# A change to a kernel

A Trainium2 kernel in raw Bass. Each change is traced through the code before it is run; then its result is given, and at the end why.

## The inputs

From the reference program:

~~~python
kernel_name = 'mk_gnn_resnorm_d2_gnn_r64_2f5480'
~~~

The reference program's inputs, by name, type and shape:

~~~text
x: float32 [50000, 128]
src: int32 [12500]
dst: int32 [12500]
edge_attr_128: float32 [12500, 128]
edge_type_8: int32 [12500]
L0_gnn_W_node: float32 [128, 128]
L0_gnn_b_node: float32 [128]
L0_gnn_W_edge: float32 [128, 128]
L0_gnn_b_edge: float32 [128]
L0_gnn_W_msg: float32 [128, 128]
L0_gnn_b_msg: float32 [128]
L1_gnn_W: float32 [2, 8, 128, 128]
L1_gnn_att_q: float32 [2, 128, 1]
L1_gnn_att_k: float32 [2, 128, 1]
L1_gnn_bias: float32 [2, 128]
~~~

## The kernel

This version passes the check below. Parts that the changes do not touch are left out, as marked.

~~~python
from contextlib import ExitStack
import concourse.bass as bass
from concourse import mybir
ALU = mybir.AluOpType
ACT = mybir.ActivationFunctionType
AX = mybir.AxisListType
F32 = mybir.dt.float32
BF16 = mybir.dt.bfloat16
I32 = mybir.dt.int32
U8 = mybir.dt.uint8
P = 128
EPS = 1e-5
SLOPE = 0.2
BIG = 1.0e30
SKIP = 1.0e6
G = 7
class Tally:
    def __init__(self, eng, sem):
        self.eng, self.sem, self.n = eng, sem, 0
    def of(self, ins):
        ins.then_inc(self.sem, 1)
        self.n += 1
        return ins
    def wait(self, n=None):
        self.eng.wait_ge(self.sem, self.n if n is None else n)
    def step(self, ins):
        self.of(ins)
        self.wait()
def graph_layers(nc, x, src, dst, ea, typ, w_node, b_node, w_edge, b_edge, w_msg, b_msg, w_rel, att_q,
                 att_k, bias, out):
    N, D = x.shape
    E = src.shape[0]
    R = w_rel.shape[1]
    TL = -(-E // P)
    NG = TL // G
    EP = P * TL
    QF, LAST = E // P, E % P
    GD = G * D
    HALVES = ((0, 512), (512, GD))
    SL = TL
    SC = SL // 2
    assert SL == 2 * SC
    FULL, REST = E // SL, E % SL
    assert D == P and TL % G == 0 and NG % 2 == 0 and QF == TL - 1 and 0 < LAST < P
    assert FULL == P - 1 and 0 < REST < SL
    BR = 10
    BC = N // P // BR
    BREM = N - BC * BR * P
    assert BREM <= P and (N // P) % BR == 0
    SLOTS = 3
    SQ = 4
    K_A = 3
    LT = NG - 1
    K_H = [K_A + LT, K_A + LT + 1 + 13]
    K_M = [K_H[0] + 1, K_H[1] + 3]
    K_E = [K_H[1], BC + 1]
    END = NG * (R - 1)
    TURN = [0] + [5 * g - 1 - max(0, g - NG + 3) for g in range(1, NG)]
    HA = 8
    N0 = (TURN[HA - 1] + 4, TURN[NG - 1] + 4)
    PIECES = 8
    STORE = [n + PIECES - 1 for n in N0]
    SUMS = [STORE[0] + o for o in (5, 8, 12, 16, 20, 23, 27, 30)]
    assert len(SUMS) == HA
    for g in range(HA, NG):
        SUMS.append(max(SUMS[-1] + 4, STORE[1] + 5, (g + 1) * (R - 1) + (4 if g < NG - 1 else 2)))
    SPARE = HA - 1
    SPREAD = [max(STORE[g >= HA], (g + 1) * (R - 1)) for g in range(NG - 1)]
    SPREAD.append(max(STORE[1], SUMS[SPARE]) + 1)
    REFILLS = [g for g in range(NG) if g != SPARE] + [SPARE]
    SLOTS_ALL = SUMS[-1] + 10
    assert STORE[1] < END
    CARRIES = ("keys", "turn", "turn", "max", None, "sum", "whole", None)
    GS = G + G % 2
    W = 2 * BR + 2 * GS
    XD, XS = 2 * BR, 2 * BR + GS
    assert BR % 2 == 0 and SQ % 2 == 0
    assert 0 < K_E[1] - K_M[1] < NG and SUMS[HA] > STORE[1] + 2
    x1_table = nc.dram_tensor("x1_table", (EP, D), F32).ap()
    h1_table = nc.dram_tensor("h1_table", (EP, D), F32).ap()
    typ_rows = nc.dram_tensor("typ_rows", (TL, P), U8).ap()
    same_rows = nc.dram_tensor("same_rows", (TL, P), U8).ap()
    alpha_rows = nc.dram_tensor("alpha_rows", (TL, P), F32).ap()
    with ExitStack() as ctx:
        def sb(name, shape, dt=F32):
            return ctx.enter_context(nc.sbuf_tensor(name, shape, dt))
        def sem(name):
            return ctx.enter_context(nc.semaphore(name))
        xs = sb("xs", [P, TL, D])
        ys = sb("ys", [P, TL, D])
        xd = sb("xd", [P, TL, D])
        work = sb("work", [P, 2, GD])
        stage = sb("stage", [P, SLOTS * BR * D])
        opT = sb("opT", [P, 2, GD])
        typB = sb("typB", [P, 2, GD], U8)
        sameB = sb("sameB", [P, 2, GD], U8)
        wr = sb("wr", [P, R, D])
        q8c = sb("q8c", [P, TL, R])
        q8r = sb("q8r", [TL, R, P])
        mixed = sb("mixed", [P, 2, P])
        identS = sb("identS", [P, P + 1 + R])
        carryF = sb("carryF", [TL, TL])
        carryB = sb("carryB", [TL, TL])
        relu_row = sb("relu_row", [P, 2, P])
        turn = sb("turn", [P, P + 1])
        far = sb("far", [1, TL])
        hotE = sb("hot_edges", [P, TL, R], U8)
        wqk = sb("wqk", [P, 2, 2 * R])
        qk = sb("qk", [P, 2, 2])
        bcol = sb("bcol", [P, 8])
        first = sb("first", [P, 2])
        tail = sb("tail", [P, 1])
        skip = sb("skip", [P, 1])
        keep = sb("keep", [TL, 2])
        epsc = sb("epsc", [P, 1])
        srcI = sb("srcI", [P, TL], I32)
        dstG = sb("dstG", [P, TL], I32)
        outI = sb("outI", [P, TL], I32)
        posI = sb("posI", [P, TL], I32)
        src1 = sb("src1", [P, TL])
        rcpC = sb("rcpC", [P, TL])
        same, nxt, pre, suf, gate, rcp, qR, t0, keyed = (sb("r_" + n, [TL, P]) for n in
                                                          ("same", "next", "pre", "suf", "gate", "rcp", "q", "t0", "keyed"))
        lg_a, fm_a, mx_a = (sb("r_" + n, [P, P]) for n in ("lg", "fm", "m"))
        colbf = sb("colbf", [P, 2, 2, SC + 1], BF16)
        st = sb("st", [P, 2, W, 3])
        sd = sb("sd", [P, 2, W])
        rs = sb("rs", [P, 2, W])
        nm = sb("nm", [P, 2, W])
        b_mean = sb("b_mean", [P, 1])
        junk = sb("junk", [P, SQ, D], U8)
        ps_y = ctx.enter_context(nc.psum_tensor("ps_y", [P, 2, 1024], F32))
        ps_t = ctx.enter_context(nc.psum_tensor("ps_t", [P, 1024], F32))
        ps_k = ctx.enter_context(nc.psum_tensor("ps_k", [P, 512], F32))
        ps_s = ctx.enter_context(nc.psum_tensor("ps_s", [P, 512], F32))
        ident = identS[:, 1:P + 1]
        identW = identS[:, 1:P + 1 + R]
        QW = P + R
        m_node, m_edge = mixed[:, 0, :], mixed[:, 1, :]
        hot = mixed[0:TL].rearrange("p a b -> p (a b)").bitcast(U8).rearrange("p (r e) -> p r e", e=P)
        lg, fm, mx = (a[0:TL, :] for a in (lg_a, fm_a, mx_a))
        lgC, fmC, mxC = (a[:, 0:TL] for a in (lg_a, fm_a, mx_a))
        k8c = opT[:, 1, 0:TL * R].rearrange("p (t r) -> p t r", r=R)
        kcol = opT[:, 1, TL * R:TL * R + TL]
        S0 = 6 * G
        def scr(n, width=1):
            return xd[:, S0 + n:S0 + n + width, :].rearrange("p a b -> p (a b)")
        srcR, typR, dstR, prevR, nextR = (scr(n)[0:TL, :].bitcast(I32) for n in range(5))
        dstS, aboveS, diffS, lowS = (scr(5 + n)[:, 0:SL].bitcast(I32) for n in range(4))
        srcF, dstF, outF = (scr(9 + n)[0:TL, :] for n in range(3))
        w_sm = scr(12, 3).rearrange("p (a b) -> p a b", a=3)
        w_mT = scr(15)
        diags = scr(16, 2)[0:TL, 0:2 * TL]
        spread = scr(18, 2)[0:TL, :]
        typ8, same8 = (scr(21 + n)[0:TL, 0:P // 4].bitcast(U8) for n in range(2))
        ones = scr(55)
        wT = xd[:, S0 + 23:S0 + 23 + 2 * R, :]
        w_all = xd[:, S0 + 23 + 2 * R:S0 + 23 + 4 * R, :]
        srcB = work[:, 0, :].bitcast(I32)
        stepT = work[:, 1, :].bitcast(BF16).rearrange("p (u e) -> p u e", u=2)
        hits = wr[:, 0:4, :].rearrange("p a b -> p (a b)").bitcast(BF16)[:, 0:G * SC].rearrange("p (t c) -> p t c", c=SC)
        def slot(c):
            b = c % SLOTS
            return stage[:, b * BR * D:(b + 1) * BR * D].rearrange("p (r d) -> p r d", d=D)
        def rows_of(c):
            return 1 if c == BC else BR
        def squared(k):
            return SQ if K_H[0] < k <= BC else 0
        def grp(t, g):
            return t[:, g * G:g * G + G, :]
        def cols_of(t, g):
            return grp(t, g).rearrange("p a b -> p (a b)")
        def grpc(t, g):
            return t[:, g * G:g * G + G]
        def masked(n):
            return work[:, n % 3, :] if n % 3 < 2 else opT[:, 0, :]
        def alpha_home(g):
            return cols_of(xs, SPARE if g == NG - 1 else g)
        def scored(t):
            o = t // 3 * 512 + t % 3 * QW
            return ps_t[:, o:o + QW]
        def scored_last(b):
            o = b * 512 + 3 * QW
            return ps_t[:, o:o + (P // 2, P // 2 + R)[b]]
        def back(t):
            return ps_s[:, t * P:(t + 1) * P] if t < 4 else ps_k[:, (t - 4) * P:(t - 3) * P]
        def wide(ap, n):
            return ap.unsqueeze(2).to_broadcast([ap.shape[0], ap.shape[1], n])
        def mid(ap, n):
            return ap.unsqueeze(1).to_broadcast([ap.shape[0], n, ap.shape[1]])
        src_in = sem("src_in"); idx_in = sem("idx_in"); par_in = sem("par_in"); w0_in = sem("w0_in"); w1_in = sem("w1_in")
        ea_in = [sem(f"ea_in{c}") for c in range(NG // 2)]
        flags_out = sem("flags_out"); srcB_in = sem("srcB_in")
        typB_in = [sem(f"typB_in{u}") for u in range(2)]
        sameB_in = [sem(f"sameB_in{u}") for u in range(2)]
        bulk_in = [sem(f"bulk_in{b}") for b in range(SLOTS)]
        bulk_out = [sem(f"bulk_out{b}") for b in range(SLOTS)]
        xs_in = [[sem(f"xs_in{j}{u}") for u in range(2)] for j in range(3)]
        xd_in = [sem(f"xd_in{u}") for u in range(2)]
        tab_out = [[sem(f"tab_out{j}{u}") for u in range(2)] for j in range(2)]
        rows_out = sem("rows_out")
        skips = sem("skips"); consts = sem("consts"); fills = sem("fills")
        src_f = sem("src_f"); src_T = sem("src_T"); src_r = sem("src_r"); flags_f = sem("flags_f")
        dst_f = sem("dst_f"); dst_T = sem("dst_T"); dst_r = sem("dst_r")
        diag_r = sem("diag_r"); diag_p = sem("diag_p"); deg_r = sem("deg_r"); deg_T = sem("deg_T")
        wmT_p = sem("wmT_p"); wmT_s = sem("wmT_s"); wrT_p = sem("wrT_p"); wrT_s = sem("wrT_s")
        bsum_r = sem("bsum_r"); mix_p = sem("mix_p"); mix_s = sem("mix_s"); c_r = sem("c_r")
        wqk_p = sem("wqk_p"); wqk_s = sem("wqk_s"); prol_d = sem("prol_d")
        pro = sem("dve_steps")
        b_sum = sem("b_sum"); b_sd = sem("b_sd"); b_rs = sem("b_rs"); b_norm1 = sem("b_norm1"); b_norm2 = sem("b_norm2")
        b_shift = sem("b_shift"); b_sq = sem("b_sq")
        p_step = sem("p_step"); p_row = sem("p_row"); p_ready = sem("p_ready")
        a_T = sem("a_T"); a_Ts = sem("a_Ts"); a_msg = sem("a_msg"); a_ys = sem("a_ys"); a_scan = sem("a_scan")
        a_norm = sem("a_norm")
        x_sum = sem("x_sum"); x_sd = sem("x_sd"); x_rs = sem("x_rs")
        x_T = sem("x_T"); x_used = sem("x_used")
        f_sum = sem("f_sum"); f_sd = sem("f_sd"); f_rs = sem("f_rs")
        f_rows = [sem(f"f_rows{j}") for j in range(3)]
        f_q = [sem(f"f_q{j}") for j in range(2)]; f_qs = [sem(f"f_qs{j}") for j in range(2)]
        q_T = sem("q_T"); q_used = sem("q_used")
        cy_in = sem("cy_in"); cy_ps = sem("cy_ps")
        w_diff = sem("w_diff")
        m_T = [sem(f"m_T{j}") for j in range(2)]; m_Ts = [sem(f"m_Ts{j}") for j in range(2)]
        m_mask = [sem(f"m_mask{j}") for j in range(2)]; m_used = [sem(f"m_used{j}") for j in range(2)]
        m_ys = [sem(f"m_ys{j}") for j in range(2)]
        k_s = [sem(f"k_s{j}") for j in range(2)]; k_c = [sem(f"k_c{j}") for j in range(2)]
        s_arg = [sem(f"s_arg{j}") for j in range(2)]; s_exp = [sem(f"s_exp{j}") for j in range(2)]
        s_alpha = [sem(f"s_alpha{j}") for j in range(2)]
        al_out = sem("al_out"); al_in = [sem(f"al_in{g}") for g in range(NG)]
        g_mul = [sem(f"g_mul{j}") for j in range(2)]
        g_scan = [sem(f"g_scan{j}") for j in range(2)]; g_act = [sem(f"g_act{j}") for j in range(2)]
        g_T = [sem(f"g_T{j}") for j in range(2)]; last_used = sem("last_used")
        refill = sem("refill")
        x_bulk = x[0:BC * BR * P].rearrange("(p r) d -> p r d", p=P)
        o_bulk = out[0:BC * BR * P].rearrange("(p r) d -> p r d", p=P)
        x1_rows = x1_table.rearrange("(t p) d -> p t d", p=P)
        h1_rows = h1_table.rearrange("(t p) d -> p t d", p=P)
        src_pad = src.unsqueeze(0)
        typ_flat = typ_rows.rearrange("t p -> (t p)").unsqueeze(0)
        same_flat = same_rows.rearrange("t p -> (t p)").unsqueeze(0)
        alpha_flat = alpha_rows.rearrange("t p -> (t p)").unsqueeze(0)
        Q16 = QF // 16 * 16
        BLOCKS = ((0, Q16), (Q16, QF))
        WHOLE = ((0, 112), (112, FULL))
        N_IDX = 4 + 3 + 3 + 3 + 3 + 2
        N_PAR = 15
        block = ctx.enter_context(nc.Block())
        @block.sync
        def _(sp):
            def load_rows(dest, v, s):
                for lo, hi in BLOCKS:
                    sp.dma_start(dest[lo:hi, :], v[lo * P:hi * P].rearrange("(t p) -> t p", p=P)).then_inc(s, 16)
                sp.dma_start(dest[QF:TL, 0:LAST], v[QF * P:E].unsqueeze(0)).then_inc(s, 16)
            def src_spread(g):
                if (g + 1) * GD <= E:
                    sp.dma_start(srcB, src_pad[:, g * GD:(g + 1) * GD].to_broadcast([P, GD])).then_inc(srcB_in, 16)
                    return
                real = E - g * GD
                sp.dma_start(srcB[:, 0:real], src_pad[:, g * GD:E].to_broadcast([P, real])).then_inc(srcB_in, 16)
                sp.dma_start(srcB[:, real:GD], src_pad[:, 0:GD - real].to_broadcast([P, GD - real])).then_inc(srcB_in, 16)
            def same_spread(n):
                g = n % NG
                sp.dma_start(sameB[:, n % 2, :], same_flat[:, g * GD:(g + 1) * GD].to_broadcast([P, GD])).then_inc(sameB_in[n % 2], 16)
            def typ_spread(n):
                g = n % NG
                sp.dma_start(typB[:, n % 2, :], typ_flat[:, g * GD:(g + 1) * GD].to_broadcast([P, GD])).then_inc(typB_in[n % 2], 16)
            def edges(c):
                t0_, t1_ = 2 * c * G, min(2 * (c + 1) * G, QF)
                sp.dma_start(ys[:, t0_:t1_, :], ea[t0_ * P:t1_ * P].rearrange("(t p) d -> p t d", p=P)).then_inc(ea_in[c], 16)
                if t1_ == QF:
                    sp.dma_start(ys[0:LAST, QF, :], ea[QF * P:E]).then_inc(ea_in[c], 16)
                    sp.dma_start(ys[LAST:P, QF, :], ea[0:P - LAST]).then_inc(ea_in[c], 16)
            def bulk_step(k):
                b = (k - 1) % SLOTS
                sp.wait_ge(b_norm2, k)
                sp.dma_start(o_bulk[:, (k - 1) * BR:k * BR, :], slot(b)).then_inc(bulk_out[b], 16)
                if k + SLOTS - 1 > BC:
                    return
                sp.wait_ge(bulk_out[b], 16 * ((k - 1) // SLOTS + 1))
                if k + SLOTS - 1 == BC:
                    sp.dma_start(slot(b)[0:BREM, 0, :], x[BC * BR * P:N]).then_inc(bulk_in[b], 16)
                    return
                c = k + SLOTS - 1
                sp.dma_start(slot(b), x_bulk[:, c * BR:(c + 1) * BR, :]).then_inc(bulk_in[b], 16)
# ... lines 285 to 320 left out
            for g in range(NG + 1):
                if 0 < g < NG - 1:
                    sp.wait_ge(p_step, g + 1)
                    src_spread(g + 1)
                if g % 2 and g // 2 + 2 < NG // 2:
                    edges(g // 2 + 2)
                if g < NG:
# ... lines 328 to 338 left out
            def alpha_store(j, half):
                sp.wait_ge(s_alpha[j], half + 1)
                if half:
                    for g in range(HA):
                        sp.wait_ge(al_in[g], 16 * (j + 1))
                    sp.dma_start(alpha_rows, lg).then_inc(al_out, 16)
                else:
                    sp.dma_start(alpha_rows[0:HA * G, :], lg[0:HA * G, :]).then_inc(al_out, 16)
                sp.wait_ge(al_out, 16 * (2 * j + half + 1))
            def alpha_spread(j, g):
                if g < NG - 1:
                    sp.wait_ge(m_used[j], (g + 1) * (R - 1))
                else:
                    sp.wait_ge(g_mul[j], SPARE + 1)
                sp.dma_start(alpha_home(g), alpha_flat[:, g * GD:(g + 1) * GD].to_broadcast([P, GD])).then_inc(al_in[g], 16)
            def sums_step(j, g):
                sp.wait_ge(g_scan[j], g + 1)
                n = (1 + j) * NG + g + 2
                if n < 3 * NG:
                    same_spread(n)
            def h1_store(g):
                sp.wait_ge(f_rows[1], g + 1)
                sp.dma_start(grp(h1_rows, g), grp(ys, g)).then_inc(tab_out[1][g % 2], 16)
            for j in range(2):
                for k in range(K_H[j], K_M[j] - 1):
                    bulk_step(k)
                for n in range(SLOTS_ALL):
                    g, r = n // (R - 1), n % (R - 1) + 1
                    if r == 2 and K_M[j] + g <= K_E[j]:
                        bulk_step(K_M[j] + g - 1)
                    if n in STORE:
                        alpha_store(j, STORE.index(n))
                    for s in range(NG):
                        if SPREAD[s] == n:
                            alpha_spread(j, s)
                        if SUMS[s] == n:
                            sums_step(j, s)
                        if j == 0 and SUMS[s] + 4 == n:
                            h1_store(s)
                    if g < NG and r == R - 1:
                        m = j * NG + g + 2
                        if m < 2 * NG:
                            sp.wait_ge(m_mask[j], (g + 1) * (R - 1))
                            typ_spread(m)
                        if j == 1 and K_M[j] + g == K_E[j]:
                            sp.wait_ge(b_norm2, BC + 1)
                            sp.dma_start(out[BC * BR * P:N], slot(BC)[0:BREM, 0, :]).then_inc(bulk_out[BC % SLOTS], 16)
                    if j == 0 and n == END:
                        sp.wait_ge(m_used[0], END)
                        sp.dma_start(wr[:], w_rel[1].rearrange("r f g -> f r g")).then_inc(w1_in, 16)
        @block.gpsimd
        def _(pool):
# ... lines 391 to 405 left out
            def gather(g, buf, table, idx, sems, bound=None, first=None):
                u = g % 2
                if g >= 2:
                    pool.wait_ge(sems[u], 16 * G * (g // 2))
                for t in range(g * G, g * G + G):
                    if first is not None:
                        behind(g, first + t - g * G)
                    extra = {} if bound is None else dict(bounds_check=bound, oob_is_err=False)
                    nc.gpsimd.indirect_dma_start(
                        out=buf[:, t, :], out_offset=None, in_=table,
                        in_offset=bass.IndirectOffsetOnAxis(ap=idx[:, t:t + 1], axis=0), **extra).then_inc(sems[u], 16)
            def behind(g, n):
# ... lines 418 to 434 left out
                elif i < 1:
                    return
                elif n == 0:
                    pool.wait_ge(a_T, 3 * i + 2)
# ... lines 439 to 449 left out
            for g in range(NG):
# ... lines 451 to 457 left out
                elif g == 1:
                    pool.wait_ge(a_ys, 1)
                if g * G + G > S0 and (g - 1) * G + G <= S0:
                    pool.wait_ge(prol_d, 1)
                    pool.wait_ge(flags_out, 32)
# ... lines 463 to 465 left out
            for j in range(2):
# ... lines 467 to 469 left out
                for g in range(NG):
                    pool.wait_ge((a_norm, refill)[j], g + 1 if j == 0 else REFILLS.index(g) + 1)
                    gather(g, xs, (x1_table, h1_table)[j], posI, xs_in[j + 1], EP - 1)
            for b in range(SLOTS):
# ... lines 474 to 484 left out
        def _(pe):
# ... lines 486 to 505 left out
            def carry_product(mat, rhs, n):
                uses[0] += 1
                pe.wait_ge(cy_in, uses[0])
                pe.matmul(ps_s[0:TL, 0:n], mat[:], rhs, start=True, stop=True).then_inc(cy_ps, 1)
            def carry_turn():
                uses[0] += 1
                pe.wait_ge(cy_in, uses[0])
                pe.transpose(ps_s[:, 0:P], turn[:, 0:P], ident).then_inc(cy_ps, 1)
# ... lines 514 to 518 left out
            def turn_group(buf, g):
                pe.wait_ge(a_Ts, turned[0])
                for t in range(g * G, g * G + G):
                    mm = pe.transpose(ps_t[:, (t - g * G) * P:(t - g * G + 1) * P], buf[:, t, :], ident)
                mm.then_inc(a_T, 1)
                turned[0] += 1
            def query_scores(j, g, ready, n):
                pe.wait_ge(ready, n)
                if g:
                    pe.wait_ge(f_qs[j], g)
                for t in range(G):
                    mm = pe.matmul(ps_k[:, 3 * P + t * R:3 * P + (t + 1) * R], ys[:, g * G + t, :], wqk[:, 0, j * R:(j + 1) * R],
                                   start=True, stop=True)
                mm.then_inc(f_q[j], 1)
            def positions(g):
                pe.wait_ge(p_step, g + 1)
                for t in range(G):
                    o = ps_y[:, 1, t * P:t * P + SC + 1]
                    for u in range(2):
                        for w in range(2):
                            mm = pe.matmul(o, stepT[:, u, t * P:(t + 1) * P], colbf[:, w, u, :],
                                           start=(u == w == 0), stop=(u == w == 1))
                mm.then_inc(p_row, 1)
            def turn_xs(g):
                pe.wait_ge(xs_in[0][g % 2], (g // 2 + 1) * (16 * G))
                turn_group(xs, g)
            def messages(g):
                if g % 2 == 0:
                    pe.wait_ge(ea_in[g // 2], 16 if g < NG - 2 else 48)
                turn_group(ys, g)
                pe.wait_ge(a_Ts, turned[0])
                if g:
                    pe.wait_ge(a_ys, g)
                for lo, hi in HALVES:
                    pe.matmul(ps_y[:, 0, lo:hi], m_node, opT[:, 0, lo:hi], start=True, stop=False)
                    mm = pe.matmul(ps_y[:, 0, lo:hi], m_edge, opT[:, 1, lo:hi], start=False, stop=True)
                mm.then_inc(a_msg, 1)
            for a in range(2 * R):
                mm = pe.matmul(ps_k[:, 2 * a:2 * a + 2], wT[:, a, :], qk[:, a // R, :], start=True, stop=True)
            mm.then_inc(wqk_p, 1)
            def rows_scores(g):
                pe.wait_ge(f_rows[0], g + 1)
                turn_group(xd, g)
                pe.wait_ge(x_used, min(g + 2, NG))
                query_scores(0, g, a_Ts, turned[0])
# ... lines 564 to 592 left out
            def ps_t_free(*until):
                for s_, n in held[0]:
                    pe.wait_ge(s_, n)
                held[0] = until
            def layer(j):
                def turn_rows(g):
                    pe.wait_ge(xs_in[j + 1][g % 2], (g // 2 + 1) * (16 * G))
                    ps_t_free((m_Ts[j], g + 1))
                    for t in range(G):
                        mm = pe.transpose(ps_t[:, t * P:(t + 1) * P], xs[:, g * G + t, :], ident)
                    mm.then_inc(m_T[j], 1)
                def back_rows(g):
                    pe.wait_ge(g_act[j], g + 1)
                    if j == 0:
                        ps_t_free((f_rows[1], g + 1), (f_qs[1], g + 1))
                    else:
                        ps_t_free((last_used, g + 1))
                    for t in range(G):
                        row = ys[:, g * G + t, :]
                        if j == 0 and t < G - 1:
                            pe.matmul(scored(t), row, identW, start=True, stop=True)
                        elif j == 0:
                            pe.matmul(scored_last(0), row, identW[:, 0:P // 2], start=True, stop=True)
                            mm = pe.matmul(scored_last(1), row, identW[:, P // 2:QW], start=True, stop=True)
                        else:
                            mm = pe.transpose(ps_t[:, t * P:(t + 1) * P], ys[:, g * G + t, :], ident)
                    mm.then_inc(g_T[j], 1)
# ... lines 620 to 633 left out
                def key_scores(g):
                    pe.wait_ge(m_Ts[j], g + 1)
                    if g:
                        pe.wait_ge(k_c[j], g)
                    for t in range(G):
                        mm = pe.matmul(ps_k[:, t * R:(t + 1) * R], xs[:, g * G + t, :], wqk[:, 1, j * R:(j + 1) * R],
                                       start=True, stop=True)
                    mm.then_inc(k_s[j], 1)
                def product(g, r, n):
# ... lines 643 to 645 left out
                    for lo, hi in HALVES:
                        if r and lo:
                            for half in range(2):
                                if N0[half] <= n < STORE[half]:
                                    carry(n - N0[half])
                        rows = masked(n)[:, lo:hi] if r else cols_of(xs, g)[:, lo:hi]
                        mm = pe.matmul(ps_y[:, u, lo:hi], wr[:, r, :], rows, start=(r == 0), stop=(r == R - 1))
                    if r:
                        mm.then_inc(m_used[j], 1)
                pe.wait_ge(f_qs[j], NG)
                for r in range(R):
# ... lines 657 to 660 left out
                for n in range(SLOTS_ALL):
                    g, r = n // (R - 1), n % (R - 1) + 1
                    if n < END:
                        if r == 1:
                            if g == 1:
                                pe.wait_ge(q_used, j + 1)
                                carry_product(carryB, q8r[:, :, 0], R)
                            pe.wait_ge(m_Ts[j], g + 1)
                            if g >= 2:
# ... lines 670 to 672 left out
                    for s in range(NG):
                        if TURN[s] + 2 == n:
                            key_scores(s)
                        if s and TURN[s] == n:
                            turn_rows(s)
                        if SUMS[s] + 2 == n:
# ... lines 679 to 687 left out
        def _(act):
            a = nc.scalar
            def copy(o, i_):
                return a.activation(o, i_, ACT.Copy)
            def out_of_psum(o, i_, producer, n, done):
                act.wait_ge(producer, n)
                copy(o, i_).then_inc(done, 1)
# ... lines 695 to 714 left out
            def root(k, lo, hi):
                h = k % 2
                return a.activation(sd[:, h, lo:hi], st[:, h, lo:hi, 2], ACT.Sqrt, bias=epsc[:, 0:1], scale=1.0 / D)
            def bulk_norm(k, half, rows=range(BR)):
                h, c, done = k % 2, k - half, (b_norm1, b_norm2)[half]
                for r in rows[:max(0, rows_of(c) - rows[0])]:
                    n, row = half * BR + r, slot(c)[:, r, :]
                    if half and r >= BR - squared(k):
                        ins = a.activation(row, row, ACT.Identity, scale=rs[:, h, n:n + 1])
                    else:
                        ins = a.activation(row, row, ACT.Identity, bias=nm[:, h, n:n + 1], scale=rs[:, h, n:n + 1])
                    if r == rows_of(c) - 1:
                        ins.then_inc(done, 1)
            def bulk_squares(k):
                act.wait_ge(b_shift, k - K_H[0])
                for r in range(BR - SQ, BR):
                    ins = a.activation(junk[:, r - BR + SQ, :], slot(k - 1)[:, r, :], ACT.Square,
                                       accum_out=st[:, k % 2, BR + r, 2:3])
                ins.then_inc(b_sq, 1)
            def bulk_root(k, first=True):
                act.wait_ge(b_sum, k + 1)
                if squared(k):
                    act.wait_ge(b_sq, k - K_H[0])
                root(k, 0 if first else BR, 2 * BR).then_inc(b_sd, 1)
            def bulk_step(k, first=True):
                if squared(k):
                    bulk_squares(k)
                bulk_root(k, first)
                act.wait_ge(b_rs, k + 1)
                if first and k >= K_H[0]:
                    bulk_norm(k, 0)
                bulk_norm(k, 1)
            def norm_rows(buf, g, h, o, done, each=False):
                for t in range(G):
                    ins = a.activation(buf[:, g * G + t, :], buf[:, g * G + t, :], ACT.Identity,
                                       bias=nm[:, h, o + t:o + t + 1], scale=rs[:, h, o + t:o + t + 1])
                    if each or t == G - 1:
                        ins.then_inc(done, 1)
            def query_scores_out(j, g):
                out_of_psum(grp(q8c, g), ps_k[:, 3 * P:3 * P + G * R].rearrange("p (t r) -> p t r", r=R), f_q[j], g + 1, f_qs[j])
            turned = [0]
            def turned_out(o):
                turned[0] += 1
                out_of_psum(o, ps_t[:, 0:GD], a_T, turned[0], a_Ts)
            def messages_out(g):
                act.wait_ge(a_msg, g + 1)
                a.activation(cols_of(ys, g), ps_y[:, 0, 0:GD], ACT.Identity, bias=bcol[:, 4:5]).then_inc(a_ys, 1)
            act.wait_ge(wqk_p, 1)
            act.wait_ge(consts, 6)
            copy(identS[:, P + 1:P + 1 + R], ps_k[:, 2 * R:4 * R].rearrange("p (a c) -> p c a", c=2)[:, 0, :])
            copy(wqk[:], ps_k[:, 0:4 * R].rearrange("p (a c) -> p c a", c=2)).then_inc(wqk_s, 1)
            act.wait_ge(c_r, 1)
            turned_out(opT[:, 0, :])
            act.wait_ge(b_sum, 1)
            root(0, 0, BR).then_inc(b_sd, 1)
            turned_out(opT[:, 1, :])
            messages_out(0)
            for k in range(1, K_A):
                bulk_step(k)
            for g in range(LT):
# ... lines 775 to 778 left out
                act.wait_ge(a_msg, g + 1)
                turned_out(opT[:, 0, :])
                if g:
                    act.wait_ge(b_rs, k + 1)
                    bulk_norm(k, 1, range(BR // 2))
                turned_out(opT[:, 1, :])
                if g:
                    norm_rows(xd, g - 1, h, XD, f_rows[0])
# ... lines 787 to 809 left out
            for j in range(2):
                def rows_T(g):
                    out_of_psum(cols_of(xs, g), ps_t[:, 0:GD], m_T[j], g + 1, m_Ts[j])
                def keys_out(g):
                    out_of_psum(grp(k8c, g), ps_k[:, 0:G * R].rearrange("p (t r) -> p t r", r=R), k_s[j], g + 1, k_c[j])
                def products_out(g):
                    out_of_psum(cols_of(ys, g), ps_y[:, g % 2, 0:GD], m_used[j], (g + 1) * (R - 1), m_ys[j])
                for k in range(K_H[j], K_M[j] - 1):
                    bulk_step(k)
                def relu_sums(g):
                    act.wait_ge(g_scan[j], g + 1)
                    a.activation(cols_of(ys, g), cols_of(ys, g), ACT.Relu, bias=bcol[:, 5 + j:6 + j]).then_inc(g_act[j], 1)
                def fill(g):
                    copy(grp(xs, g), mid(relu_row[:, 0, :], G)).then_inc(refill, 1)
                def h1_out(g):
                    act.wait_ge(g_T[0], g + 1)
                    rows, six = ys[:, g * G:g * G + G - 1, :], slice(g * G, g * G + G - 1)
                    banks = ps_t[:].rearrange("p (b c) -> p b c", b=2)
                    both = banks[:, :, 0:3 * QW].rearrange("p b (t c) -> p b t c", c=QW)
                    copy(rows.rearrange("p (b t) d -> p b t d", b=2), both[:, :, :, 0:P])
                    copy(ys[:, g * G + G - 1, :].rearrange("p (b d) -> p b d", b=2),
                         banks[:, :, 3 * QW:3 * QW + P // 2]).then_inc(f_rows[1], 1)
                    copy(q8c[:, six, :].rearrange("p (b t) r -> p b t r", b=2), both[:, :, :, P:QW])
                    copy(q8c[:, g * G + G - 1, :], scored_last(1)[:, P // 2:]).then_inc(f_qs[1], 1)
                def last_norm(g):
                    act.wait_ge(f_sum, g + 1)
                    root(g, XD, XD + G).then_inc(f_sd, 1)
                    act.wait_ge(f_rs, g + 1)
                    norm_rows(xd, g, g % 2, XD, f_rows[2], each=g == NG - 1)
# ... lines 839 to 846 left out
                for n in range(SLOTS_ALL):
                    g, r = n // (R - 1), n % (R - 1) + 1
                    k = K_M[j] + g
                    for half in range(2):
                        if n == N0[half] + 3:
# ... lines 852 to 855 left out
                            ins.then_inc(s_exp[j], 1)
                    if k <= K_E[j] and r == 1:
                        bulk_norm(k - 1, 1, range(BR // 2, BR))
                    if k < K_E[j] and r == 3 and squared(k):
                        bulk_squares(k)
                    if k < K_E[j] and r == 4:
                        bulk_root(k)
                    if k < K_E[j] and r == 6:
                        act.wait_ge(b_rs, k + 1)
                        bulk_norm(k, 0)
                    if k < K_E[j] and r == 7:
                        bulk_norm(k, 1, range(BR // 2))
                    for s in range(NG):
                        if TURN[s] + 2 == n:
                            keys_out(s)
                        if s and TURN[s] == n:
                            rows_T(s)
                        if SUMS[s] == n:
                            relu_sums(s)
                        if j == 0 and SUMS[s] + 3 == n:
                            h1_out(s)
                            if s not in (SPARE, NG - 1):
                                fill(s)
                        if j == 1 and SUMS[s] + 6 == n:
                            last_norm(s)
                    if j == 1 and r == 3 and k == K_E[j]:
                        bulk_step(BC + 1, first=False)
                    if n < END and r == R - 1:
                        products_out(g)
                if j == 0:
# ... lines 886 to 889 left out
        def _(dve):
            v = nc.vector
            T = Tally(dve, pro)
            STT, TT, TS = v.scalar_tensor_tensor, v.tensor_tensor, v.tensor_scalar
# ... lines 894 to 929 left out
            def spread_steps(g):
                dve.wait_ge(srcB_in, 16 * (g + 1 if g < NG - 1 else g + 2))
                T.of(TS(stepT[:, 0, :], srcB, first[:, 0:1], None, ALU.is_ge))
                T.wait()
                TS(stepT[:, 1, :], srcB, first[:, 1:2], None, ALU.is_ge).then_inc(p_step, 1)
# ... lines 935 to 946 left out
            def hand_over():
                uses[0] += 1
                dve.sem_inc(cy_in, 1)
            def take():
                dve.wait_ge(cy_ps, uses[0])
            def carried():
                hand_over()
                take()
# ... lines 955 to 972 left out
            def scales(k, lo, hi):
                T.step(v.reciprocal(rs[:, k % 2, lo:hi], sd[:, k % 2, lo:hi]))
                if hi == 2 * BR:
                    hi -= squared(k)
                return STT(nm[:, k % 2, lo:hi], st[:, k % 2, lo:hi, 1], -1.0, rs[:, k % 2, lo:hi], ALU.mult, ALU.mult)
            def pair_stats(h, o, rows):
                both = rows.rearrange("p a d -> p d a")
                return v.bn_stats(st[:, h, o:o + 2, :].rearrange("p a c -> p (a c)"), both)
            def single_stats(h, o, row):
                twice = row.unsqueeze(2).to_broadcast([P, D, 2])
                return v.bn_stats(st[:, h, o:o + 2, :].rearrange("p a c -> p (a c)"), twice)
            def bulk_first(k, pairs=range(BR // 2)):
                dve.wait_ge(bulk_in[k % SLOTS], 16 * (k // SLOTS + 1))
                if k == BC:
                    if 0 in pairs:
                        T.of(single_stats(k % 2, 0, slot(k)[:, 0, :]))
                    return
                for r in pairs:
                    T.of(pair_stats(k % 2, 2 * r, slot(k)[:, 2 * r:2 * r + 2, :]))
            def bulk_shift(k):
                if k <= K_H[0]:
                    for r in range(BR):
                        row = slot(k - 1)[:, r, :]
                        T.of(STT(row, row, rs[:, (k - 1) % 2, r:r + 1], relu_row[:, 1, :], ALU.mult, ALU.add))
                    return
                dve.wait_ge(b_norm1, k - K_H[0])
                rows = slot(k - 1)[:, 0:rows_of(k - 1), :]
                TT(rows, rows, mid(relu_row[:, 1, :], rows_of(k - 1)), ALU.add).then_inc(b_shift, 1)
            def bulk_second(k, pairs=range(BR // 2)):
                for r in pairs:
                    if r == 0:
                        if k <= K_H[0]:
                            T.wait()
                        else:
                            dve.wait_ge(b_shift, k - K_H[0])
                    if k - 1 == BC:
                        T.of(single_stats(k % 2, BR, slot(k - 1)[:, 0, :]))
                        return
                    if 2 * r < BR - squared(k):
                        T.of(pair_stats(k % 2, BR + 2 * r, slot(k - 1)[:, 2 * r:2 * r + 2, :]))
            def bulk_sums():
                T.wait()
                dve.sem_inc(b_sum, 1)
            def bulk_scales(k, lo=0, hi=2 * BR):
                dve.wait_ge(b_sd, k + 1)
                scales(k, lo, hi).then_inc(b_rs, 1)
            def bulk_step(k, first=True):
                if first:
                    bulk_first(k)
                bulk_shift(k)
                bulk_second(k)
                bulk_sums()
                bulk_scales(k, 0 if first else BR)
            def bulk_piece(n, k):
                if 0 < n < 3:
                    bulk_first(k, range((n - 1) * 3, min(n * 3, BR // 2)))
                elif n == 3:
                    bulk_shift(k)
                elif n == 4:
                    bulk_second(k)
                    bulk_sums()
                elif n == 6:
                    bulk_scales(k)
            def row_stats(buf, g, h, o):
                for t in range(0, G - 1, 2):
                    T.of(pair_stats(h, o + t, buf[:, g * G + t:g * G + t + 2, :]))
                if G % 2:
                    T.of(single_stats(h, o + G - 1, buf[:, g * G + G - 1, :]))
# ... lines 1041 to 1054 left out
            def running_sums(g, n, done):
                dve.wait_ge(sameB_in[n % 2], 16 * (n // 2 + 1))
                ins = scan(cols_of(ys, g), sameB[:, n % 2, :], cols_of(ys, g), tail[:, 0:1] if g else 0.0, ALU.mult, ALU.add)
                if g < NG - 1:
                    T.step(ins)
                    ins = v.tensor_copy(tail[:], ys[:, g * G + G - 1, P - 1:P])
                ins.then_inc(done, 1)
# ... lines 1062 to 1066 left out
            for g in range(NG):
# ... lines 1068 to 1083 left out
                if g < LT:
                    search(g, lambda n: bulk_shift(k) if n == 0 else bulk_second(k, range((n - 1) * 2, min(n * 2, BR // 2))))
                    bulk_sums()
                    spread_steps(g + 1)
                    dve.wait_ge(b_sd, k + 1)
                    scales(k, 0, W).then_inc(b_rs, 1)
            def last_x1(n):
                if n == 1:
                    dve.wait_ge(x_sd, 1)
                    scales(K_A + LT, XD, W).then_inc(x_rs, 1)
# ... lines 1094 to 1104 left out
            for r in range(R):
                T.of(TS(hotE[:, :, r], ps_s[:, 0:TL], float(r), None, ALU.is_equal))
            for j in range(2):
                bulk_step(K_H[j])
                dve.wait_ge((w0_in, w1_in)[j], 16)
                T.step(TT(wr[:, 1:R, :], wr[:, 1:R, :], mid(wr[:, 0, :], R - 1), ALU.subtract))
                dve.sem_inc(w_diff, 1)
                T.step(TS(t0[:], nxt[:], -1.0, 1.0, ALU.mult, ALU.add))
                dve.wait_ge(q_T, j + 1)
                T.step(TT(q8r[:], ps_y[0:TL, 1, :].rearrange("p (r e) -> p r e", e=P), mid(t0[:], R), ALU.mult))
                dve.sem_inc(q_used, 1)
                for r in range(R):
                    T.of(scan(q8r[:, r, ::-1], nxt[:, ::-1], q8r[:, r, ::-1], 0.0, ALU.mult, ALU.add))
                T.wait()
                hand_over()
                for k in range(K_H[j] + 1, K_M[j]):
                    bulk_step(k)
                def own_queries():
                    take()
                    for r in range(R):
                        T.of(STT(q8r[:, r, :], suf[:], ps_s[0:TL, r:r + 1], q8r[:, r, :], ALU.mult, ALU.add))
                    T.wait()
                    T.step(TT(q8r[:], q8r[:], hot[:], ALU.mult))
                    T.step(v.tensor_reduce(qR[:], q8r[:].rearrange("p r e -> p e r"), AX.X, ALU.add))
                def chain(p, half):
                    if p == 0:
                        lo, hi = (HA, NG) if half else (0, HA)
                        own = slice(lo * G, hi * G)
                        if not half:
                            T.of(v.memset(kcol[:, HA * G:TL], 0.0))
                        dve.wait_ge(k_c[j], hi)
                        T.step(TT(k8c[:, own, :], k8c[:, own, :], hotE[:, own, :], ALU.mult))
                        T.step(v.tensor_reduce(kcol[:, own], k8c[:, own, :], AX.X, ALU.add))
                        hand_over()
                    elif p == 1:
                        take()
                        if half:
                            dve.wait_ge(al_out, 16 * (2 * j + 1))
                        T.step(TT(keyed[:], qR[:], ps_s[0:TL, 0:P], ALU.add))
                        T.step(STT(lg, keyed[:], SLOPE, keyed[:], ALU.mult, ALU.max))
                        if not half:
                            dve.wait_ge(skips, 1)
                            T.step(TS(lg, lg, skip[0:TL, 0:1], None, ALU.add))
                        T.step(scan(fm, gate[:], lg, -BIG, ALU.add, ALU.max))
                        T.step(v.tensor_copy(turn[0:TL, 0:1], fm[:, P - 1:P]))
                        hand_over()
                    elif p == 2:
                        take()
                        T.of(scan(turn[0:1, 1:TL + 1], far[0:1, :], ps_s[0:1, 0:TL], -BIG, ALU.add, ALU.max))
                        T.step(v.memset(turn[0:1, 0:1], -BIG))
                        hand_over()
                    elif p == 3:
                        take()
                        T.step(v.tensor_copy(mx[:, 0:1], ps_s[0:TL, 0:1]))
                        T.step(scan(fm, gate[:], lg, mx[:, 0:1], ALU.add, ALU.max))
                        T.step(TT(t0[:], nxt[:], fm, ALU.mult))
                        T.step(TT(t0[:], fm, t0[:], ALU.subtract))
                        T.step(scan(mx[:, ::-1], nxt[:, ::-1], t0[:, ::-1], 0.0, ALU.mult, ALU.add))
                        hand_over()
                    elif p == 4:
                        take()
                        T.step(STT(mx, suf[:], ps_s[0:TL, 0:1], mx, ALU.mult, ALU.add))
                        if half:
                            T.of(TT(keep[:, 0:1], keep[:, 0:1], mx[:, P - 1:P], ALU.subtract))
                        else:
                            T.of(v.tensor_copy(keep[:, 0:1], mx[:, P - 1:P]))
                        T.step(TT(lg, lg, mx, ALU.subtract))
                        dve.sem_inc(s_arg[j], 1)
                    elif p == 5:
                        dve.wait_ge(s_exp[j], half + 1)
                        T.step(scan(fm, same[:], lg, 0.0, ALU.mult, ALU.add))
                        hand_over()
                    elif p == 6:
                        take()
                        T.step(STT(fm, pre[:], ps_s[0:TL, 0:1], fm, ALU.mult, ALU.add))
                        T.step(TT(t0[:], nxt[:], fm, ALU.mult))
                        T.step(TT(t0[:], fm, t0[:], ALU.subtract))
                        T.step(scan(rcp[:, ::-1], nxt[:, ::-1], t0[:, ::-1], 0.0, ALU.mult, ALU.add))
                        hand_over()
                    elif p == 7:
                        take()
                        T.step(STT(rcp[:], suf[:], ps_s[0:TL, 0:1], rcp[:], ALU.mult, ALU.add))
                        T.step(TS(rcp[:], rcp[:], 1e-16, None, ALU.add))
                        if not half:
                            T.step(v.tensor_copy(keep[:, 1:2], rcp[:, P - 1:P]))
                        T.step(v.reciprocal(rcp[:], rcp[:]))
                        T.step(TT(lg, lg, rcp[:], ALU.mult))
                        dve.sem_inc(s_alpha[j], 1)
                def own_part():
                    T.step(TT(keep[:, 1:2], keep[:, 1:2], rcp[:, P - 1:P], ALU.mult))
                    T.step(TT(keep[:, 1:2], keep[:, 1:2], keep[:, 0:1], ALU.mult))
                    hand_over()
                def weighted(g):
                    if g == HA:
                        take()
                        T.step(TT(tail[:], tail[:], ps_s[:, 0:1], ALU.mult))
                    dve.wait_ge(m_ys[j], g + 1)
                    dve.wait_ge(al_in[g], 16 * (j + 1))
                    TT(cols_of(ys, g), alpha_home(g), cols_of(ys, g), ALU.mult).then_inc(g_mul[j], 1)
                    dve.wait_ge(g_mul[j], g + 1)
                    running_sums(g, (1 + j) * NG + g, g_scan[j])
                def last_rows(g):
                    dve.wait_ge(g_T[1], g + 1)
                    T.step(TT(cols_of(xd, g), ps_t[:, 0:GD], cols_of(xd, g), ALU.add))
                    dve.sem_inc(last_used, 1)
                    row_stats(xd, g, g % 2, XD)
                    T.wait()
                    dve.sem_inc(f_sum, 1)
                def last_scales(g):
                    dve.wait_ge(f_sd, g + 1)
                    scales(g, XD, XD + G).then_inc(f_rs, 1)
                for n in range(SLOTS_ALL):
                    g, r = n // (R - 1), n % (R - 1) + 1
                    if n < END:
                        k = K_M[j] + g
                        m = j * NG + g
                        piece = bulk_piece if k < K_E[j] else lambda n, k: None
                        if r == 1:
                            dve.wait_ge(m_Ts[j], g + 1)
                            dve.wait_ge(typB_in[m % 2], 16 * (m // 2 + 1))
                            piece(0, k)
                        if n >= 3:
                            dve.wait_ge(m_used[j], n - 2)
                        STT(masked(n), typB[:, m % 2, :], float(r), cols_of(xs, g),
                            ALU.is_equal, ALU.mult).then_inc(m_mask[j], 1)
                        piece(r, k)
                    for half in range(2):
                        if N0[half] <= n <= STORE[half]:
                            chain(n - N0[half], half)
                    if n == STORE[1] + 1:
                        own_part()
                    for s in range(NG):
                        if SUMS[s] == n:
                            weighted(s)
                        if j == 1 and SUMS[s] + 6 == n:
                            last_rows(s)
                        if j == 1 and SUMS[s] + 7 == n:
                            last_scales(s)
                    if n == 3 * (R - 1) - 1:
                        own_queries()
                    if j == 1 and n < END and r == 3 and K_M[j] + g == K_E[j]:
                        bulk_step(BC + 1, first=False)
_INS = ['x', 'src', 'dst', 'edge_attr_128', 'edge_type_8', 'L0_gnn_W_node', 'L0_gnn_b_node', 'L0_gnn_W_edge',
        'L0_gnn_b_edge', 'L0_gnn_W_msg', 'L0_gnn_b_msg', 'L1_gnn_W', 'L1_gnn_att_q', 'L1_gnn_att_k', 'L1_gnn_bias']
def kernel(**inputs):
    import numpy as np
    import concourse.bacc as bacc
    from concourse.bass_utils import run_bass_kernel_spmd
    nc = bacc.Bacc("TRN2", target_bir_lowering=False, num_devices=1)
    arrays, args = {}, []
    for name in _INS:
        a = np.ascontiguousarray(inputs[name])
        arrays[f"in_{name}"] = a
        args.append(nc.dram_tensor(f"in_{name}", a.shape, mybir.dt.from_np(a.dtype), kind="ExternalInput").ap())
    args.append(nc.dram_tensor("out_0", inputs["x"].shape, F32, kind="ExternalOutput").ap())
    graph_layers(nc, *args)
    r = run_bass_kernel_spmd(nc, [arrays], core_ids=[0])
    return r.results[0]["out_0"]
~~~

## The check

Each version is built for the chip and then run in the instruction-level simulator with its race detector on. The run must end, and the outputs must be finite and agree with the reference within bounds. A version can fail by a data race, a semaphore race, a deadlock, NaN or inf, wrong values, a read of memory that it has not written, or a refusal by the build. The simulator fills memory that was never written with NaN and refuses most reads of bytes that still belong to an earlier tile.

## Change 1, to the kernel above

~~~diff
--- before.py
+++ after.py
@@ -96,7 +96,7 @@
         sameB = sb("sameB", [P, 2, GD], U8)
         wr = sb("wr", [P, R, D])
         q8c = sb("q8c", [P, TL, R])
-        q8r = sb("q8r", [TL, R, P])
+        q8_home = sb("q8r", [P, R, P])
         mixed = sb("mixed", [P, 2, P])
         identS = sb("identS", [P, P + 1 + R])
         carryF = sb("carryF", [TL, TL])
@@ -140,6 +140,7 @@
         hot = mixed[0:TL].rearrange("p a b -> p (a b)").bitcast(U8).rearrange("p (r e) -> p r e", e=P)
         lg, fm, mx = (a[0:TL, :] for a in (lg_a, fm_a, mx_a))
         lgC, fmC, mxC = (a[:, 0:TL] for a in (lg_a, fm_a, mx_a))
+        q8r = q8_home[0:TL]
         k8c = opT[:, 1, 0:TL * R].rearrange("p (t r) -> p t r", r=R)
         kcol = opT[:, 1, TL * R:TL * R + TL]
         S0 = 6 * G
@@ -172,8 +173,16 @@
             return grp(t, g).rearrange("p a b -> p (a b)")
         def grpc(t, g):
             return t[:, g * G:g * G + G]
+        FOUR = 3 * (R - 1) + 3
+        assert FOUR % 12 == 0
         def masked(n):
-            return work[:, n % 3, :] if n % 3 < 2 else opT[:, 0, :]
+            u = n % (3 if n < FOUR else 4)
+            return (work[:, 0, :], work[:, 1, :], opT[:, 0, :],
+                    q8_home[:].rearrange("p r e -> p (r e)")[:, 0:GD])[u]
+        def freed(n):
+            if n < FOUR + 3:
+                return n - 2
+            return 0 if n == FOUR + 3 else n - 3
         def alpha_home(g):
             return cols_of(xs, SPARE if g == NG - 1 else g)
         def scored(t):
@@ -1197,6 +1206,7 @@
                 def weighted(g):
                     if g == HA:
                         take()
+                        dve.wait_ge(g_scan[j], g)
                         T.step(TT(tail[:], tail[:], ps_s[:, 0:1], ALU.mult))
                     dve.wait_ge(m_ys[j], g + 1)
                     dve.wait_ge(al_in[g], 16 * (j + 1))
@@ -1223,8 +1233,8 @@
                             dve.wait_ge(m_Ts[j], g + 1)
                             dve.wait_ge(typB_in[m % 2], 16 * (m // 2 + 1))
                             piece(0, k)
-                        if n >= 3:
-                            dve.wait_ge(m_used[j], n - 2)
+                        if n >= 3 and freed(n):
+                            dve.wait_ge(m_used[j], freed(n))
                         STT(masked(n), typB[:, m % 2, :], float(r), cols_of(xs, g),
                             ALU.is_equal, ALU.mult).then_inc(m_mask[j], 1)
                         piece(r, k)
~~~

### Trace

1. Hunks in order.
- Hunk 1: `q8r` of [TL, R, P] becomes `q8_home` of [P, R, P], the tensor string still "q8r".
- Hunk 2: `q8r = q8_home[0:TL]`, a view at partition 0.
- Hunk 3: `FOUR = 3 * (R - 1) + 3` with an assert. `masked(n)` rotates three buffers for n < FOUR and four after that, the fourth being 896 columns of `q8_home`. A new `freed(n)` gives the `m_used[j]` threshold.
- Hunk 4: `dve.wait_ge(g_scan[j], g)` in `weighted` at g == HA, before the multiply on `tail`.
- Hunk 5: the mask loop waits on `freed(n)` in place of n - 2, and skips the wait when it is 0.

2. Shapes. `hot` takes `mixed` as 256 fp32 = 1024 bytes per partition and splits it into (r e) with e = 128, so it has 8 rows. `TT(q8r[:], q8r[:], hot[:])` then needs R = 8. R - 1 = 7, FOUR = 24, and 24 % 12 = 0, so the assert holds. `q8_home` has 8 * 128 = 1024 columns per partition, and GD = 896 fits. The free size per partition is still 4096 bytes. An SBUF tensor on fewer partitions reserves its bytes on all 128 anyway, so space does not grow.

3. Legality of the view. The printed uses of `q8r` are `q8r[:]`, `q8r[:, :, 0]`, `q8r[:, r, ::-1]` and `q8r[:, r, :]`. `mx` is already an AP view and is sliced `[:, ::-1]`, so this form is in use. The fourth mask operand is fp32 in SBUF starting at partition 0, like `work`. It is legal as a VectorE output and as a TensorE moving operand. Each matmul takes `[:, lo:hi]`, at most 512 columns.

4. Does the ring change at n = 24 reuse a buffer still being read? Product n raises `m_used[j]` to n + 1.
- n = 23: u = 2, last holder 20, wait 21. Correct.
- n = 24: u = 0, last holder 21, freed = 22. Products 0..21 are done.
- n = 25: u = 1, last holder 22, freed = 23. Correct.
- n = 26: u = 2, last holder 23, freed = 24. Correct.
- n = 27: u = 3, no mask held it before, freed = 0, no wait.
- n = 28: u = 0, last holder 24, freed = 25. Correct.
- n = 31: u = 3, last holder 27, freed = 28. Correct.
- n = END - 1: last holder n - 4, freed = n - 3, which covers it exactly.
The printed `rows = masked(n)[:, lo:hi]` in `product` uses the same function, so both engines agree on the buffer. The lines of `product` at 643 to 645, presumably with the `m_mask` wait, are left out and untouched.

5. Is `q8_home` dead at n = 27, where no wait stands? Its layer data is written before the loop. TensorE reads `q8r[:, :, 0]` in `carry_product(carryB, ...)` at g == 1, r == 1, n = 7. `own_queries` runs at n == 20 after that iteration's mask. Its `take()` waits for `cy_ps`, raised by that matmul's completion. The three reads and writes that follow end in `T.wait()` or `T.step`, the last being the reduce into `qR`. By n = 21 no reader is left, and later chain code uses `qR` only. The skipped wait at 27 is closed.

6. Layer boundary: layer 1 rewrites `q8r[:]` from `ps_y`. Are layer 0's fourth-buffer reads finished? `weighted(NG - 1)` makes VectorE wait `m_ys[0] >= NG`. ScalarE raises that in `products_out` after `m_used[0] >= NG * (R - 1)`, which is END. All products of layer 0 are therefore complete, and so are the masks they read. The same chain covers layer 1's n = 0, 1, 2, which have no wait, and the three older buffers.

7. The threshold is now one lower. Which orders rode on the old one? The Trainium skill's VectorE page warns that the DRAIN makes no same-engine read-after-write safe, so VectorE results need some wait or an explicit drain. The old wait at n proved mask n - 3 complete. With masks issued after the producer, that also covered the producer. Candidates are VectorE instructions outside `T`.
- `tail`: its `tensor_copy` raises `g_scan`, not `pro`. At g == HA, `T.step(TT(tail...))` reads it. SUMS[HA] may be only SUMS[7] + 4. The old wait proved mask SUMS[7] + 1, issued after the copy. The new one proves only mask SUMS[7], issued before `weighted(7)`. This is a real gap, unless something closes it.

8. Hunk 4 closes it. `g_scan[j] >= 8` is reached only when the eighth `running_sums` (g = 7) has finished its copy. The counter has 8 increments by then, all issued earlier on the same queue, so the wait cannot hang. It stands before the multiply.

9. Other readers of `tail`: the scan in `running_sums(g)` for g >= 1. Between the copy and that scan stands `dve.wait_ge(g_mul[j], g + 1)`, on a multiply issued after the copy in the strict FIFO VectorE queue. No mask wait is needed. At HA the multiply on `tail` is a `T.step`.

10. Other untallied producers. The `nm` STT raises `b_rs`, and ScalarE waits on it. `bulk_shift`'s TT raises `b_shift`, and `bulk_second` waits on it. The product in `weighted` raises `g_mul`, waited on at once. The chain and `own_part` use `T.step`, or `T.of` followed by a wait. `last_rows` and `last_scales` use `g_T`, `T.wait` and `f_sd`. None leans on `m_used`.

11. Cross-engine uses of VectorE's position. `typ_spread` waits `m_mask[j] >= (g + 1) * (R - 1)`, so `typB` is not overwritten early when masks run further ahead. `alpha_spread` waits on `m_used` itself before writing `xs` groups, which implies the masks were done. Masks of a new group still wait `m_Ts` and `typB_in`. `opT[:, 1]`, home of `k8c` and `kcol`, is not in the ring.

12. PSUM. In the layers, VectorE reads `ps_s` only after `take()`, and carries write it only after `hand_over()`. One more mask in flight touches no bank. `ps_y` is written per product and read by ScalarE after `m_used`. The left-out lines 670 to 672 wait there for g >= 2 and do not change.

13. Deadlock: every changed wait has a lower threshold or is dropped, and the added one counts earlier work. Instruction order on each queue is unchanged, so no cycle is created.

14. Forecast: a pass. The riskiest new access is the mask written into `q8_home` at n = 27 with no wait, closed by `take()` and the last `T.step` of `own_queries` at n = 20. Next is the `tail` multiply at HA, closed by `dve.wait_ge(g_scan[j], g)`. What remains uncertain is only unseen use of `q8r` in left-out lines.

Verdict before the run: it passes the check (chance of passing: 90 in 100).

### Result

The version passed the check. It also gave the right result on a Trainium2 chip.

## Why change 1 passed

A near version failed with a data race:

~~~text
RaceCondition: Single-core race (core 0)
READ(tail) without proper synchronization with prior op WRITE(tail) which is DVE instruction #1054, but this READ is only synchronized with DVE instructions through #1053.
Prior Instruction I-8439 : DVE TensorCopy wait:S[dve_steps]>=894 out=[dt.float32@tail_set:[[1, 128], [1, 1]]] in=[dt.float32@ys_set+7167:[[12544, 128], [1, 1]]]  update:S[g_scan0]++1
Current Instruction I-8460 : DVE TensorTensor wait:S[cy_ps]>=16 out=[dt.float32@tail_set:[[1, 128], [1, 1]]] in=[dt.float32@tail_set:[[1, 128], [1, 1]], dt.float32@ps_s_set:[[512, 128], [1, 1]]] op=AluOpType.mult  update:S[dve_steps]++1
~~~

From that version to this one:

~~~diff
--- before.py
+++ after.py
@@ -1207,4 +1207,5 @@
                     if g == HA:
                         take()
+                        dve.wait_ge(g_scan[j], g)
                         T.step(TT(tail[:], tail[:], ps_s[:, 0:1], ALU.mult))
                     dve.wait_ge(m_ys[j], g + 1)
~~~

With a fourth mask buffer, the `m_used[j]` threshold falls from `n - 2` to `n - 3` from n = 28. That earlier wait had also ordered `tail`.

The row length 12544 in the message gives TL = 98 and NG = 14, hence `SUMS[7]` = 75 and `SUMS[8]` = 79. At n = 75, `running_sums` copies into `tail` and increments `g_scan[j]`. At n = 79 the old wait for 77 covered mask 76, issued after that copy. `freed(79)` = 76 covers only mask 75, issued before it. `take()` does not help: `own_part` hands over at n = 74, before the copy.

The near version, which lacks `dve.wait_ge(g_scan[j], g)`, reports exactly this pair: the TensorCopy that writes `tail` with `S[g_scan0]++1`, as DVE #1054, against the multiply waiting only on `S[cy_ps]>=16` and ordered through #1053. Waiting for `g_scan[j]` to reach 8 orders it.

The deciding rule is that a VectorE read of an earlier VectorE write needs a wait or an explicit drain. The message shows it, and the VectorE page of the Trainium skill states that the DRAIN after every DVE op does not make this safe.

The new buffer holds because `own_queries` finishes with `q8r` at n = 20, seven trips before n = 27.

The trace in hindsight. The forecast was right. Steps 7 and 8 decided it: they found the lost order on `tail` and the line that restores it, and the near run names that pair.

Step 11 is false in "`alpha_spread` waits on `m_used` itself before writing `xs` groups": for g = NG - 1 it waits `g_mul[j]` for `SPARE + 1` = 8, which protects the `SPARE` group it overwrites.

Step 4 presumed the `m_mask` wait in `product`, and step 12 assumed what lines 670 to 672 wait for and that every PSUM carry write follows `hand_over()`; those lines are left out. The pass settles the doubt about unseen uses of `q8r` for this check, and the separate chip run gave the right result.

To carry over. When a deeper buffer ring lowers or drops a semaphore threshold, list the same-engine read-after-write pairs that the old threshold ordered incidentally, such as a carried scalar like `tail`, and check that each is still covered by a wait or an explicit drain.
